# A change to a kernel

A Trainium2 kernel in raw Bass. Each change is traced through the code before it is run; then its result is given, and at the end why.

## The inputs

The reference program's inputs, by name, type and shape:

~~~text
L0_attn_a_u: float32 [16, 256, 128]
L0_attn_a_A_log: float32 [64]
L0_attn_a_D: float32 [128]
L0_attn_a_C_re: float32 [128, 64]
L0_attn_a_C_im: float32 [128, 64]
L0_attn_a_log_dt: float32 [128]
L0_attn_b_W_attn: float32 [768, 128]
L0_attn_b_W_proj: float32 [128, 512]
L0_ffn_Wg: float32 [128, 8]
L0_ffn_bg: float32 [8]
L0_ffn_W1: float32 [8, 128, 256]
L0_ffn_b1: float32 [8, 256]
L0_ffn_W2: float32 [8, 256, 128]
L0_ffn_b2: float32 [8, 128]
~~~

## The kernel

This version passes the check below. Parts that the changes do not touch are left out, as marked.

~~~python
import math
from contextlib import ExitStack
from dataclasses import dataclass
import numpy as np
import concourse.bass as bass
from concourse import mybir
F32 = mybir.dt.float32
F16 = mybir.dt.float16
U32 = mybir.dt.uint32
I32 = mybir.dt.int32
ALU = mybir.AluOpType
ACT = mybir.ActivationFunctionType
AX_X = mybir.AxisListType.X
P = 128
BATCH, SEQ, D = 16, 256, 128
HALVES = SEQ // P
TILES = BATCH * HALVES
STATES = 64
EXPERTS, HIDDEN = 8, 256
HBLK = HIDDEN // P
HEADS, SETS = 16, 4
HD = D // HEADS
EPS = 1e-5
FREQ = 2 * SEQ
BANK = 512
QUARTER = 64
QUARTERS = SEQ // QUARTER
GROUPS = D // 4
# ... lines 29 to 31 left out
CONV_TILES = CONV_BATCHES * HALVES
FFN_TILES = 4
FFN_CHUNKS = TILES // FFN_TILES
CH = FFN_TILES * P
# ... lines 36 to 51 stand in the diff
WSCALE = 64.0
WG_SCALE = 1024.0
W_MIN, W_MAX, B1_MAX = 2.0 ** -3, 2.0 ** 7, 2.0 ** 13
B2_SCALE = 4.0
# ... lines 56 to 60 left out
ROWS = 2 * LANES * HD
def dft_constants():
# ... lines 63 to 67 left out
    cos_last = cos[:P].copy()
# ... lines 69 to 72 left out
    sin_packed = sin.copy()
# ... lines 74 to 78 left out
    def by_sample(m):
        return np.ascontiguousarray(m.T.reshape(HALVES, P, m.shape[0]).transpose(1, 0, 2)).astype(np.float32)
# ... lines 81 to 98 left out
def build_in(nc, dr, out, ctx):
    def sb(name, shape, dt=F32, of=ctx):
        return of.enter_context(nc.sbuf_tensor(name, shape, dt))
    def sem(name):
        return ctx.enter_context(nc.semaphore(name))
    psum = ctx.enter_context(nc.psum_tensor("psum", [P, 8 * BANK], F32))
    def bank(n):
        return psum[:, n * BANK:(n + 1) * BANK]
# ... lines 107 to 115 left out
    normed = sb("normed", [P, TILES, D])
# ... lines 117 to 121 left out
    eye = sb("eye", [P, P])
# ... lines 123 to 128 left out
    w2 = sb("w2_parts", [P, 2, EXPERTS * HBLK, D], F16)
    b2, b2_parts = sb("b2", [EXPERTS, D]), sb("b2_parts", [COMB_ROWS, CH], F16)
    eye_half = sb("eye_half", [P, P], F16)
    wqkv = sb("wqkv", [P, (SETS + 2) * D])
    wqkv_parts = sb("wqkv_parts", [P, 2, SETS + 2, D], F16)
    wproj = sb("wproj", [P, SETS, D])
# ... lines 135 to 142 left out
    with ExitStack() as own:
        w1_whole = sb("w1_whole", [P, EXPERTS, HIDDEN], of=own)
        w2_whole = sb("w2_whole", [P, EXPERTS * HBLK, D], of=own)
        b2_whole = sb("b2_whole", [COMB_ROWS, CH], of=own)
        tap_cols = sb("tap_in", [P, 2 * 2 * GROUPS + QUARTER + 1], of=own)
        skip_d = sb("skip_d", [1, D], of=own)
        folded = sb("folded", [P, 2, 2, BANK], of=own)
# ... lines 150 to 156 left out
        tap_rows = sb("tap_rows", [P, GROUPS // LANES, 2 * QUARTER], of=own)
        ktap = sb("ktap", [P, HALVES, D], of=own)
        khat = sb("khat", [P, 5, D], of=own)
        prod = sb("prod", [P, 2, 4, BANK], of=own)
        yhat = sb("yhat", [P, 2, 4, BANK], of=own)
    with ExitStack() as own:
        at_x = sb("at_x", [P, 2, 2, SEQ], F16, of=own)
# ... lines 164 to 179 stand in the diff
    with ExitStack() as own:
        hidden_whole = sb("hidden_whole", [P, HRING, HBLK, CH], of=own)
        gen_w1 = sb("gen_w1", [P, EXPERTS, HIDDEN], of=own)
        gen_w2 = sb("gen_w2", [P, EXPERTS * HBLK, D], of=own)
    with ExitStack() as own:
        gen_xt = sb("gen_xt", [P, SEQ], of=own)
        gen_qk = sb("gen_qk", [P, SETS + 1, SEQ], of=own)
        gen_v = sb("gen_v", [P, HALVES, D], of=own)
        q_h, k_h = sb("gen_q_head", [HD, SETS, SEQ], of=own), sb("gen_k_head", [HD, SEQ], of=own)
        v_h = sb("gen_v_head", [P, HALVES, HD], of=own)
# ... lines 190 to 195 left out
        o_h = sb("gen_out", [P, SETS * HALVES, HD], of=own)
        gen_tok, gen_rows = sb("gen_out_tokens", [P, SETS * D], of=own), sb("gen_out_rows", [P, SETS * P], of=own)
    BH = BATCH * HEADS
    kept_x = nc.dram_tensor("kept_x", [P, TILES, D], F32, kind="Internal").ap()
    scratch = nc.dram_tensor("qk_parts", [2, ROWS, QUADS, SETS + 2, SEQ], F16, kind="Internal").ap()
    dq = nc.dram_tensor("gen_q", [BH, SETS, HD, SEQ], F32, kind="Internal").ap()
    dk = nc.dram_tensor("gen_k", [BH, HD, SEQ], F32, kind="Internal").ap()
    dv = nc.dram_tensor("gen_v_rows", [BH, SEQ, HD], F32, kind="Internal").ap()
    do = nc.dram_tensor("gen_o", [BH, SETS, SEQ, HD], F32, kind="Internal").ap()
# ... lines 205 to 208 left out
    s_cols, s_small, s_forward, s_taps, s_inverse, s_w1, s_w2, s_expw, s_attw = (sem(n) for n in (
        "landed_tap_cols", "landed_small", "landed_forward", "landed_taps", "landed_inverse", "landed_w1", "landed_w2",
        "landed_expert_rows", "landed_attn_weights"))
    s_x = [sem(f"landed_x{i}") for i in range(CONV_CHUNKS)]
    s_kept, s_stored = sem("kept_x_stored"), sem("out_stored")
# ... lines 214 to 221 left out
    def new_norm(tag):
        return Norm(*(sem(f"{tag}_{n}") for n in ("bn_stats", "bn_aggr", "var_eps", "rstd", "normed")))
    conv_norm, expert_norm, mixed_norm = new_norm("conv"), new_norm("expert"), new_norm("mixed")
    half_ready = sem("minus_half_set")
    dt_ready, z_ready, leaped, weight_zeroed, weight_ready, gridded, gridded_too, powered, tapped = (sem(n) for n in (
        "neg_a_dt", "z_ready", "leaped", "weight_zeroed", "weight_ready", "gridded", "gridded_by_gpsimd", "powered",
        "tapped"))
    ktap_copied, khat_up, khat_copied = sem("ktap_copied"), sem("khat_up"), sem("khat_copied")
    ktap_moved, skip_added = sem("ktap_moved"), sem("skip_added")
    rows_first, rows_second, taps_turned = sem("first_tap_rows"), sem("second_tap_rows"), sem("taps_turned")
    scaled, high_cut, w1_low, w2_low, qkv_low = (sem(n) for n in (
        "weights_scaled", "high_cut", "w1_low_cut", "w2_low_cut", "qkv_low_cut"))
    wg_high, wg_cut, logits_begun = sem("wg_high_cut"), sem("wg_cut"), sem("logits_begun")
    b2_scaled, b2_high, b2_cut = sem("b2_scaled"), sem("b2_high_cut"), sem("b2_cut")
    transformed, multiplied, combined, inverted, conv_out = (sem(n) for n in (
        "transformed", "multiplied", "combined", "inverted", "conv_out"))
    conv_negated, offset_ready, mean_negated, route_offset, conv_normed, fold_first, summed_up, differed = (sem(n) for n in (
        "conv_mean_negated", "offset_ready", "mean_negated", "route_offset", "conv_normed_by_scalar", "first_folded", "fold_sums", "fold_differences"))
    xt_up, xt_copied, xt_high, xt_low, logit_up, routed, gap_exp = (sem(n) for n in (
        "xt_up", "xt_copied", "xt_high", "xt_low", "logits_up", "routed", "gap_exp"))
    combt_up, combt_copied, base_up, based = (sem(n) for n in ("comb_t_up", "comb_t_copied", "base_up", "based"))
    last_down, last_accum = sem("last_expert_down"), sem("last_expert_accumulated")
    hid_up, relued, low_first, low_second, down_up, accum = (sem(n) for n in (
        "hidden_up", "relued", "low_first_half", "low_second_half", "down_up", "accumulated"))
    STEPS = 13
    STACK = 2 * 2 * LANES * 16
    ranged, range_up, counted, count_up, judged = (sem(n) for n in (
        "weight_ranged", "weight_range_up", "counted", "count_up", "judged"))
    zeroed, at_up, at_high, at_low, qkv_up, hi_done, lo_done, v_up, v_copied = (sem(n) for n in (
# ... lines 251 to 258 stand in the diff
    g_pe, g_act, g_dve, g_dma = (sem(n) for n in ("gen_tensor", "gen_scalar", "gen_vector", "gen_dma"))
    l_in, l_p, l_v, l_t, l_a, l_out = (sem(n) for n in (
        "loop_loads", "loop_tensor", "loop_vector", "loop_inverse", "loop_scalar", "loop_stores"))
    IN, PEN, VN, AN, OUTN = 16 * (2 + HALVES), 3, 5, 2, 16 * SETS
# ... lines 263 to 272 left out
    first = Experts(0, False, stream, mixed, hidden_first, hidden_parts_first, w1, w2)
# ... lines 274 to 292 left out
    def vector_norm_tiles(e, norm, i, x, t0, n):
        e.wait_ge(norm.rstd, i + 1)
        for t in range(t0, t0 + n):
            last = e.tensor_scalar(normed[:, t, :], x[:, t, :], meanvar[:, t, 0:1], rstd[:, t:t + 1],
# ... lines 297 to 301 left out
        tiles = range(ch * CONV_TILES, (ch + 1) * CONV_TILES)
# ... lines 303 to 313 left out
    def gpsimd_conv_offset(e, ch):
        tiles = slice(ch * CONV_TILES, (ch + 1) * CONV_TILES)
        e.tensor_scalar(offset[:, tiles], meanvar[:, tiles, 0], -1.0, None, ALU.mult).then_inc(conv_negated, 1)
        e.wait_ge(conv_norm.rstd, ch + 1)
        e.wait_ge(conv_negated, ch + 1)
        e.tensor_tensor(offset[:, tiles], offset[:, tiles], rstd[:, tiles], ALU.mult).then_inc(offset_ready, 1)
# ... lines 320 to 332 left out
    def vector_fold_first(e):
        wait_to_fold(e, 0)
        fold(e, 0, 0, ALU.add).then_inc(fold_first, 1)
        fold(e, 0, 1, ALU.subtract).then_inc(fold_first, 1)
# ... lines 337 to 339 left out
    def vector_fold(e, ch):
        wait_to_fold(e, ch)
        fold(e, ch, 1, ALU.subtract).then_inc(differed, 1)
    def sync_loads(e):
# ... lines 344 to 348 left out
        e.dma_start(eye[:], dr["c_eye"]).then_inc(s_small, 16)
# ... lines 350 to 366 left out
        e.dma_start(wproj[:], dr["w_proj_rows"]).then_inc(s_attw, 16)
# ... lines 368 to 373 left out
    def scalar_taps(e):
        e.wait_ge(s_cols, 16)
        e.activation(neg_a[:], tap_cols[:, 4 * GROUPS + QUARTER:], ACT.Exp)
        e.activation(dt[:], log_dt, ACT.Exp).then_inc(dt_ready, 1)
# ... lines 378 to 381 left out
        for i, (lo, hi) in enumerate(GRIDS):
            if i + 1 == len(GRIDS):
                e.wait_ge(tapped, 1)
                e.copy(tap_rows[:, 0:LANES, :].rearrange("p g l -> p (g l)"), bank(6)).then_inc(rows_first, 1)
            e.wait_ge(gridded, i + 1)
            piece = powers[:, lo:hi, :].rearrange("p n l -> p (n l)")
            e.activation(piece, piece, ACT.Exp).then_inc(powered, 1)
# ... lines 389 to 393 left out
        for i, (lo, hi) in enumerate(((0, 4), (4, 5))):
            e.wait_ge(khat_up, i + 1)
            e.copy(khat[:, lo:hi, :], bank(7 - i)[:, 0:(hi - lo) * P]).then_inc(khat_copied, 1)
    def ktap_move(s, r):
        turned = psum[QUARTER * s:QUARTER * (s + 1), 4 * BANK:6 * BANK]
# ... lines 399 to 408 left out
    def vector_taps(e):
        e.wait_ge(dt_ready, 1)
        e.tensor_scalar(z[:], dt[:], neg_a[:, 0:1], -1.0, ALU.mult, ALU.mult).then_inc(z_ready, 1)
# ... lines 412 to 415 left out
        for j in range(2):
            rows = slice(j * STATES, (j + 1) * STATES)
# ... lines 418 to 425 left out
        e.tensor_copy(tap_rows[:, LANES:, :].rearrange("p g l -> p (g l)"), bank(7)).then_inc(rows_second, 1)
# ... lines 427 to 436 left out
    def tensor_taps(e):
        e.wait_ge(weight_ready, 1)
        for g in range(GROUPS):
# ... lines 440 to 442 left out
            lane, at = g % LANES, g // LANES * 2 * QUARTER
# ... lines 444 to 449 left out
        for half, landed in enumerate((rows_first, rows_second)):
# ... lines 451 to 468 left out
    def scalar_scale(e, whole, source, landed, count):
        e.wait_ge(landed, count)
        e.mul(whole, source, WSCALE).then_inc(scaled, 1)
    def scalar_cut(e, i, whole):
        e.wait_ge(scaled, i + 1)
        e.copy(CUTS[i][1][0], whole).then_inc(high_cut, 1)
    def scalar_conv(e):
# ... lines 476 to 485 left out
        e.mul(wg_parts[:, 0:EXPERTS], wg[:], WG_SCALE).then_inc(wg_high, 1)
        e.mul(b2_whole[:], b2_whole[:], B2_SCALE).then_inc(b2_scaled, 1)
        e.wait_ge(b2_scaled, 1)
        e.copy(b2_parts[:], b2_whole[:]).then_inc(b2_high, 1)
# ... lines 490 to 492 left out
    def gpsimd_cut_biases(e):
        low = slice(COMB, 2 * COMB)
        e.wait_ge(b2_high, 1)
        e.tensor_tensor(b2_parts[low, :], b2_whole[low, :], b2_parts[low, :], ALU.subtract).then_inc(b2_cut, 1)
    def vector_cut_routing(e):
        e.wait_ge(wg_high, 1)
        e.scalar_tensor_tensor(out=wg_parts[:, EXPERTS:], in0=wg[:], scalar=WG_SCALE, in1=wg_parts[:, 0:EXPERTS],
                               op0=ALU.mult, op1=ALU.subtract).then_inc(wg_cut, 1)
    def gpsimd_low_weights(e, i, n):
        flat, (high, low) = CUTS[i]
        share = flat.shape[1] // CONV_CHUNKS
        cols = slice(n * share, (n + 1) * share)
# ... lines 505 to 532 left out
    def gpsimd_combine(e, ch, f):
# ... lines 534 to 537 left out
        e.tensor_tensor(yhat[:, s, f, :], prod[:, f, 0, :], prod[:, f, 1, :], ALU.subtract).then_inc(combined, 1)
# ... lines 539 to 541 left out
    def tensor_inverse(e, ch):
# ... lines 543 to 545 left out
        for h in range(HALVES):
            if ch:
                e.wait_ge(conv_out, HALVES * (ch - 1) + h + 1)
            if ch in APART:
                blocks = ((0, 0), (1, 1)) if h == 0 else ((2, 2), (3, 3))
            else:
                blocks = ((0, 0), (1, 1), (2 + 2 * h, 2), (3 + 2 * h, 3))
# ... lines 553 to 584 left out
        tiles = slice(ch * FFN_TILES, (ch + 1) * FFN_TILES)
# ... lines 586 to 615 left out
    def scalar_xt(e, m, ch):
# ... lines 617 to 620 left out
        e.copy(xt[:, s, :], bank(6)).then_inc(xt_copied, 1)
        if not m.whole:
            e.copy(xt_parts[:, s, 0, :], bank(6)).then_inc(xt_high, 1)
    def gpsimd_xt_low(e, m, ch):
        s = ch % 2
        e.wait_ge(xt_high, m.at + ch + 1)
        e.tensor_tensor(xt_parts[:, s, 1, :], xt[:, s, :], xt_parts[:, s, 0, :], ALU.subtract).then_inc(xt_low, 1)
    def logits_whole(m, ch):
        return m.whole or ch == 1 or (m is first and ch == 0)
    def tensor_logits(e, m, ch):
# ... lines 631 to 639 left out
        for i in range(FFN_TILES):
# ... lines 641 to 644 left out
            else:
                to = bias_bank(m, ch)[:, 2 * i * EXPERTS:2 * (i + 1) * EXPERTS]
# ... lines 647 to 649 left out
    def vector_top(e, m, ch):
# ... lines 651 to 656 left out
        else:
# ... lines 658 to 661 left out
            e.scalar_tensor_tensor(out=logits[:, s], in0=made[:, :, 1], scalar=1.0 / WG_SCALE, in1=logits[:, s],
                                   op0=ALU.mult, op1=ALU.add).then_inc(routed, 1)
# ... lines 664 to 671 left out
        e.tensor_tensor(gap[:, s, :], top[:, s, :, 1], top[:, s, :, 0], ALU.subtract).then_inc(routed, 1)
    def scalar_gap(e, m, ch):
        n, s = m.at + ch, ch % 2
        e.wait_ge(routed, STEPS * n + 4)
        e.activation(gap[:, s, :], gap[:, s, :], ACT.Exp).then_inc(gap_exp, 1)
    def vector_pick(e, m, ch):
        n, s = m.at + ch, ch % 2
        at = STEPS * n
# ... lines 680 to 685 left out
        e.tensor_tensor(wpair[:, s, 1, :], wpair[:, s, 0, :], gap[:, s, :], ALU.mult).then_inc(routed, 1)
# ... lines 687 to 690 left out
    def vector_comb(e, m, ch):
        n, s = m.at + ch, ch % 2
        at = STEPS * n
# ... lines 694 to 700 left out
        if n >= 2:
            e.wait_ge(accum, EXPERTS * (n - 1))
# ... lines 703 to 707 left out
        e.tensor_scalar(comb_y[:, s], comb[:, s], 1.0 if m.whole else 1.0 / WSCALE, None, ALU.mult).then_inc(routed, 1)
        e.wait_ge(routed, at + 11)
        e.tensor_tensor(comb_parts[:, s, 2, :], whole, comb_parts[:, s, 0, :], ALU.subtract).then_inc(routed, 1)
# ... lines 711 to 725 left out
    def scalar_comb_t(e, m, ch):
# ... lines 727 to 730 left out
        if m.whole:
            e.copy(comb_t[:, s, :], bank(6)[0:EXPERTS, :]).then_inc(combt_copied, 1)
        else:
            e.copy(comb_rows[:, s, :], bank(6)[0:COMB_ROWS, 0:P]).then_inc(combt_copied, 1)
# ... lines 735 to 745 left out
    def vector_base(e, m, ch):
# ... lines 747 to 749 left out
        e.scalar_tensor_tensor(out=m.y[:, t0:t0 + FFN_TILES, :], in0=bias_bank(m, ch).rearrange("p (t m) -> p t m", m=D),
                               scalar=1.0 if m.whole else 1.0 / B2_SCALE, in1=m.x[:, t0:t0 + FFN_TILES, :],
                               op0=ALU.mult, op1=ALU.add).then_inc(based, 1)
    def tensor_up(e, m, ch, ex):
# ... lines 754 to 759 left out
        for k in range(HBLK):
# ... lines 761 to 763 left out
            cols = slice(k * P, (k + 1) * P)
            if m.whole:
                e.matmul(bank(u % 4), m.w1[:, ex, cols], xt[:, s, :], start=True, stop=True).then_inc(hid_up, 1)
# ... lines 767 to 771 left out
    def scalar_relu(e, m, ch, ex):
        i = (m.at + ch) * EXPERTS + ex
        r = i % HRING
        scale = 1.0 if m.whole else 1.0 / WSCALE
# ... lines 776 to 785 left out
    def vector_low(e, m, ch, ex):
# ... lines 787 to 789 left out
        e.tensor_tensor(m.hidden_parts[:, r, 1, 0, :], m.hidden[:, r, 0, :], m.hidden_parts[:, r, 0, 0, :],
                        ALU.subtract).then_inc(low_first, 1)
    def gpsimd_low(e, m, ch, ex):
# ... lines 793 to 795 left out
        e.tensor_tensor(m.hidden_parts[:, r, 1, 1, :], m.hidden[:, r, 1, :], m.hidden_parts[:, r, 0, 1, :],
                        ALU.subtract).then_inc(low_second, 1)
# ... lines 798 to 806 left out
    def tensor_down(e, m, ch, ex):
# ... lines 808 to 819 left out
        if i >= 2 and not is_last(m, ch, ex):
            e.wait_ge(accum, i - 1)
# ... lines 822 to 832 left out
    def vector_accumulate(e, m, ch, ex):
# ... lines 834 to 838 left out
        else:
            e.wait_ge(accum, i)
# ... lines 841 to 850 left out
        last.then_inc(accum, 1)
# ... lines 852 to 855 left out
    def vector_mixed_stats(e, ch):
        e.wait_ge(accum, EXPERTS * (ch + 1))
# ... lines 858 to 868 left out
    def vector_range(e, step):
# ... lines 870 to 884 left out
        elif step == EXPERTS + 2:
            e.wait_ge(ranged, EXPERTS + 2)
            e.wait_ge(counted, 3)
            e.tensor_scalar(within[:], extents[:], W_MIN * WSCALE, None, ALU.is_ge).then_inc(ranged, 1)
            e.wait_ge(ranged, EXPERTS + 3)
            e.scalar_tensor_tensor(out=within[:, 4:5], in0=extents[:, 4:5], scalar=W_MAX * WSCALE, in1=within[:, 4:5],
                                   op0=ALU.is_le, op1=ALU.mult)
            e.scalar_tensor_tensor(out=within[:, 0:3], in0=extents[:, 0:3], scalar=W_MAX * WSCALE, in1=within[:, 0:3],
                                   op0=ALU.is_le, op1=ALU.mult)
# ... lines 894 to 898 left out
    def tensor_range(e):
        e.wait_ge(based, 2 * FFN_CHUNKS)
        e.wait_ge(ranged, EXPERTS + 1)
        for n in range(4):
            last = e.transpose(bank(7)[0:1, n * P:(n + 1) * P], extent[:, n:n + 1], eye[:])
        last.then_inc(range_up, 1)
    def at_bank(b):
        return 7 if b == 0 else 6
    def tensor_at_x(e, b):
        e.wait_ge(mixed_norm.out, HALVES * b // FFN_TILES + 1)
        if b == 0:
            e.wait_ge(based, FFN_CHUNKS - 1)
        elif b == 2:
# ... lines 912 to 930 stand in the diff
    def qkv_sets(j):
        return range(2 * j, min(2 * j + 2, SETS + 1))
    def tensor_qk(e, b, j):
# ... lines 934 to 944 left out
        to = bank(qkv_bank(b, j))
        for n, g in enumerate(qkv_sets(j)):
            for i, (w_part, x_part) in enumerate(PRODUCTS):
                last = e.matmul(to[:, n * SEQ:(n + 1) * SEQ], wqkv_parts[:, w_part, g, :], at_x[:, b % 2, x_part, :],
                                start=(i == 0), stop=(i == len(PRODUCTS) - 1))
        last.then_inc(qkv_up, 1)
    def qk_places(b, j, part):
        if j < 2:
            return parts[:, b % 2, part, 2 * j:2 * j + 2, :]
        blocks = parts[:, b % 2].rearrange("p h g t -> p (h g) t")
        at = (KEYS, SETS + 2 + SWAPPED) if part == 0 else (SWAPPED, SETS + 2 + KEYS)
        return blocks[:, at[0]:at[1] + 1:at[1] - at[0], :]
# ... lines 957 to 960 left out
    def scalar_qk_high(e, b, j):
        e.wait_ge(qkv_up, 3 * b + j + 1)
        e.mul(qk_places(b, j, 0), qk_source(b, j), 1.0 / WSCALE).then_inc(hi_done, 1)
    def vector_qk_high(e, b, j):
# ... lines 965 to 967 left out
        e.tensor_scalar(qk_places(b, j, 0), qk_source(b, j), 1.0 / WSCALE, None, ALU.mult).then_inc(hi_done, 1)
    def vector_qk_low(e, b, j):
        e.wait_ge(hi_done, 3 * b + j + 1)
        high = qk_places(b, j, 0) if j < 2 else parts[:, b % 2, 0, KEYS:KEYS + 1, :].to_broadcast([P, 2, SEQ])
        e.scalar_tensor_tensor(out=qk_places(b, j, 1), in0=qk_source(b, j), scalar=1.0 / WSCALE, in1=high, op0=ALU.mult,
                               op1=ALU.subtract).then_inc(lo_done, 1)
    def sync_stack(e, b):
# ... lines 975 to 978 left out
        for c in range(QUADS):
            e.dma_start(scratch[s].rearrange("(p h) c g t -> p h c (g t)", h=2)[:, :, c],
                        parts[c * SLOT:(c + 1) * SLOT, s].rearrange("p h g t -> p h (g t)")).then_inc(s_parts[s], 16)
        e.wait_ge(s_parts[s], 64 * (b // 2 + 1))
        if b >= 2:
            e.wait_ge(scored, STEPS_B * (b - 1))
        for lane in range(LANES):
            rows = scratch[s, 2 * HD * lane:2 * HD * (lane + 1)]
            for twice in range(2):
                at = slice(SLOT * lane + 2 * HD * twice, SLOT * lane + 2 * HD * (twice + 1))
                e.dma_start(qstack[at, s].rearrange("p c g t -> p c (g t)"),
                            rows[:, :, 0:SETS, :].rearrange("p c g t -> p c (g t)")).then_inc(s_stack[s], 16)
                e.dma_start(kstack[at, s], rows[:, :, KEYS + twice, :]).then_inc(s_stack[s], 16)
    def tensor_v(e, b):
        s = b % 2
        if b == 0:
            e.wait_ge(combt_copied, FFN_CHUNKS)
        elif b + 1 < BATCH:
# ... lines 997 to 1020 stand in the diff
        b, c, t = step_of(n)
        s, to = b % 2, psum[:, TILE * (n % 2):TILE * (n % 2 + 1)]
        if n >= 2:
            e.wait_ge(exped, n - 1)
        elif n == 1:
            e.wait_ge(relued, HBLK * EXPERTS * FFN_CHUNKS)
            e.wait_ge(accum, EXPERTS * FFN_CHUNKS - LAG)
        else:
# ... lines 1029 to 1111 stand in the diff
            e.scalar_tensor_tensor(out=in_bounds[:], in0=rd, scalar=RDEN_MAX, in1=in_bounds[:], op0=ALU.is_le,
                                   op1=ALU.mult).then_inc(in_count, 1)
        else:
            e.scalar_tensor_tensor(out=in_bounds[:], in0=rd, scalar=RDEN_MIN, in1=in_bounds[:], op0=ALU.is_ge,
                                   op1=ALU.mult).then_inc(in_count, 1)
    def project_bank(b):
        return bank(6) if b + 1 < BATCH else bank(7)
    def tensor_project(e, b, h):
# ... lines 1120 to 1122 left out
        elif b + 3 == BATCH and h == 0:
            e.wait_ge(v_copied, BATCH - 1)
        elif b + 3 == BATCH:
            e.wait_ge(attn_done, HALVES * b + 1)
        elif b + 2 == BATCH and h == 0:
            e.wait_ge(routed, STEPS * FFN_CHUNKS + 1)
        elif b + 2 == BATCH:
            e.wait_ge(attn_done, HALVES * b + 1)
# ... lines 1131 to 1137 stand in the diff
        tile = HALVES * b + h
        e.wait_ge(projected, tile + 1 if b + 1 < BATCH else HALVES * (b + 1))
        if b == 0:
            e.wait_ge(s_kept, 16 * CONV_CHUNKS)
        e.tensor_tensor(stream[:, tile, :], project_bank(b)[:, h * P:(h + 1) * P], mixed[:, tile, :], ALU.add)\
# ... lines 1143 to 1150 left out
    def tensor_count(e):
        e.wait_ge(combt_copied, 2 * FFN_CHUNKS)
        e.wait_ge(counted, 1)
        e.transpose(bank(6)[0:1, 0:P], good[:, 1:2], eye[:])
        e.wait_ge(ranged, EXPERTS + 1)
        e.transpose(bank(6)[0:1, P:2 * P], extent[:, 4:5], eye[:]).then_inc(count_up, 1)
# ... lines 1157 to 1360 left out
                    elif ex in (2, 3, 4):
                        vector_qk_low(e, 1, ex - 2)
        for due in TAIL:
            vector_accumulate(e, first, *due)
# ... lines 1365 to 1372 stand in the diff
        for ch in range(FFN_CHUNKS):
            for ex in range(EXPERTS):
                gpsimd_low(e, first, ch, ex)
                if ch == 0 and ex in WEIGHTS_BESIDE:
# ... lines 1377 to 1380 left out
                if ch + 1 < FFN_CHUNKS:
                    gpsimd_route(e, first, ch + 1, routing_step(ch + 1, ex))
                if ch in (1, 2) and ex == 3:
                    gpsimd_mixed_rstd(e, ch - 1)
# ... lines 1385 to 1397 stand in the diff
                    tensor_up(e, second, ch, ex)
                if (ch, ex) == (0, 0):
                    e.wait_ge(attn_done, HALVES * (BATCH - 1))
                    tensor_comb_t(e, second, 0)
# ... lines 1402 to 1419 left out
    def scalar_second(e):
        e.wait_ge(scored, LAST)
# ... lines 1422 to 1428 left out
    def vector_second(e):
        for ch in range(FFN_CHUNKS):
            for ex in range(EXPERTS):
                vector_low(e, second, ch, ex)
                if (ch, ex) == (0, 0):
                    vector_turn(e, LAST // 4 - 1)
# ... lines 1435 to 1473 left out
    def sync_store_last(e):
        for t in range(0, FFN_TILES, FFN_TILES // 2):
            if t == 0:
                e.wait_ge(last_accum, FFN_TILES // 2)
            else:
                e.wait_ge(accum, 2 * EXPERTS * FFN_CHUNKS)
            at = slice(TILES - FFN_TILES + t, TILES - FFN_TILES // 2 + t)
            e.dma_start(out_tiles[:, at, :], mixed[:, at, :]).then_inc(s_stored, 16)
    def sync_store(e, m, ch, stored_of):
        t0 = ch * FFN_TILES
        e.wait_ge(accum, EXPERTS * (m.at + ch + 1))
        e.dma_start(out_tiles[:, t0:t0 + FFN_TILES, :], mixed[:, t0:t0 + FFN_TILES, :]).then_inc(stored_of, 16)
    LAST = BATCH * STEPS_B
    STARTS = [divmod(n, STEPS_B) for n in range(LAST)]
    def tensor_beside(e, b, at):
# ... lines 1489 to 1496 left out
        if b + 1 == BATCH:
            if at == 0:
                e.wait_ge(v_copied, BATCH)
# ... lines 1500 to 1503 left out
                tensor_project(e, b - 1, at // 10)
    def tensor_attention(e):
        for n in range(LAST):
# ... lines 1507 to 1516 stand in the diff
                e.wait_ge(down_up, EXPERTS * FFN_CHUNKS)
            scalar_exp(e, n)
            if n == LAST - STEPS_B:
                scalar_xt(e, second, 0)
            elif n == LAST - STEPS_B + 6:
# ... lines 1522 to 1533 left out
        if b and at in (6 if b + 1 < BATCH else 9, 10):
# ... lines 1535 to 1558 left out
    def vector_attention(e):
        for n in range(LAST):
# ... lines 1561 to 1563 left out
    def gpsimd_attention(e):
        for n in range(LAST):
            b, at = STARTS[n]
            if at == 3 and b % 2 == 0 and b // 2 + 2 < FFN_CHUNKS:
                gpsimd_mixed_rstd(e, b // 2 + 2)
            if at == 3 and b % 2 and b >= 3:
                gpsimd_route_rstd(e, second, (b - 3) // 2)
# ... lines 1571 to 1576 stand in the diff
    def tensor_general_experts(e, m, weights_landed):
        e.wait_ge(g_weights, weights_landed)
        for ch in range(FFN_CHUNKS):
            tensor_xt(e, m, ch)
# ... lines 1581 to 1593 left out
    def vector_general_experts(e, m):
        for ch in range(FFN_CHUNKS):
# ... lines 1596 to 1602 left out
            if m is gen_first:
                e.wait_ge(accum, EXPERTS * (m.at + ch + 1))
# ... lines 1605 to 1611 left out
    def sync_general(e):
# ... lines 1613 to 1615 left out
        e.wait_ge(accum, GEN)
        e.wait_ge(mixed_norm.out, 2 * FFN_CHUNKS)
        e.dma_start(gen_masked[:], dr["c_masked"]).then_inc(g_dma, 16)
        for b in range(BATCH):
            heads = slice(b * HEADS, (b + 1) * HEADS)
            e.wait_ge(g_act, 2 * (b + 1))
            for g in range(SETS):
                e.dma_start(dq[heads, g], gen_qk[:, g, :]).then_inc(g_dma, 16)
            e.dma_start(dk[heads], gen_qk[:, SETS, :]).then_inc(g_dma, 16)
            for h in range(HALVES):
                e.dma_start(dv[heads, h * P:(h + 1) * P, :].rearrange("n t d -> t n d"),
                            gen_v[:, h, :].rearrange("t (n d) -> t n d", d=HD)).then_inc(g_dma, 16)
# ... lines 1628 to 1641 left out
        for t in range(TILES):
# ... lines 1643 to 1645 left out
            for n in range(HEADS):
                e.dma_start(
                    gen_tok[:].rearrange("p (g l c d) -> p g l c d", g=SETS, l=LANES, d=HD)[:, :, n % LANES, n // LANES, :],
                    do[b * HEADS + n, :, h * P:(h + 1) * P, :].rearrange("g t d -> t g d")).then_inc(g_dma, 16)
# ... lines 1650 to 1655 left out
    def tensor_general(e):
        tensor_general_experts(e, gen_first, 32)
        e.wait_ge(accum, GEN)
# ... lines 1659 to 1697 left out
        for t in range(TILES):
            e.wait_ge(g_dma, 16 + WROTE * BATCH + 16 * HEADS * (t + 1))
# ... lines 1700 to 1709 left out
    def scalar_general(e):
        scalar_general_experts(e, gen_first)
        e.wait_ge(accum, GEN)
        for b in range(BATCH):
            e.wait_ge(g_pe, 2 * b + 1)
            e.copy(gen_xt[:], psum[:, 0:SEQ]).then_inc(g_act, 1)
# ... lines 1716 to 1724 left out
        with e.Fori(0, BH) as i:
# ... lines 1726 to 1731 left out
            e.copy(turned_w[:].rearrange("p g n -> p (g n)"), psum[:, SETS * BANK:2 * SETS * BANK]).then_inc(l_a, 1)
        for t in range(TILES):
            e.wait_ge(g_pe, 2 * BATCH + 2 * t + 1)
            e.copy(gen_rows[:], psum[:, 0:SETS * P]).then_inc(g_act, 1)
        e.wait_ge(g_dve, TILES)
        scalar_general_experts(e, gen_second)
    def vector_general(e):
# ... lines 1739 to 1741 left out
        with e.Fori(0, BH) as i:
# ... lines 1743 to 1750 left out
            e.tensor_scalar(shift[:], peak[:], -SCALE, None, ALU.mult).then_inc(l_v, 1)
# ... lines 1752 to 1754 left out
            e.tensor_tensor(weights[:], weights[:], inv_total[:].rearrange("p (n a) -> p n a", a=1).to_broadcast(
                [P, SETS * HALVES, SEQ]), ALU.mult).then_inc(l_v, 1)
            e.wait_ge(l_p, i * PEN + 3)
            e.tensor_copy(o_h[:], psum[:, 0:SETS * HALVES * HD].rearrange("p (n d) -> p n d", d=HD)).then_inc(l_v, 1)
        for t in range(TILES):
            e.wait_ge(g_pe, 2 * BATCH + 2 * t + 2)
            e.tensor_tensor(stream[:, t, :], psum[:, BANK:BANK + D], mixed[:, t, :], ALU.add).then_inc(g_dve, 1)
# ... lines 1762 to 1769 left out
    def unless_good(e, body, found):
        e.wait_ge(accum, MAIN)
# ... lines 1772 to 1824 left out
def kernel(**inputs):
# ... lines 1826 to 1845 left out
    blocks = np.zeros((3, FFN_TILES, EXPERTS, FFN_TILES, D), np.float32)
# ... lines 1847 to 1858 left out
~~~

## The check

Each version is built for the chip and then run in the instruction-level simulator with its race detector on. The run must end, and the outputs must be finite and agree with the reference within bounds. A version can fail by a data race, a semaphore race, a deadlock, NaN or inf, wrong values, a read of memory that it has not written, or a refusal by the build. The simulator fills memory that was never written with NaN and refuses most reads of bytes that still belong to an earlier tile.

## Change 1, to the kernel above

~~~diff
--- before.py
+++ after.py
@@ -36,16 +36,19 @@
 QUADS, LANES = 4, 4
 SLOT = 32
 SCALE = 1.0 / math.sqrt(HD)
-PAIRS = SETS // 2
 TILE = 3 * BANK
-BOTH = None
-STEPS_Q = (((0, 0, 0), (1, 0, 0), (2, 1, BOTH)),
-           ((2, 0, 0), (3, 0, 0), (0, 1, BOTH)),
-           ((1, 1, BOTH), (3, 1, BOTH), (0, 0, 1)),
-           ((1, 0, 1), (2, 0, 1), (3, 0, 1)))
-SUMS_Q = ((0, 0, 1), (1, 0, 2), (1, 1, 2), (0, 1, 3))
+EARLY, LATE, ACROSS = range(3)
+BLK = P // 2
+STEPS_Q = (((EARLY, 0, 0), (EARLY, 1, BANK), (LATE, 2, 2 * BANK)),
+           ((EARLY, 2, 0), (EARLY, 3, BANK), (LATE, 0, 2 * BANK)),
+           ((ACROSS, 0, 0), (ACROSS, 2, BANK), (LATE, 1, 2 * BANK), (LATE, 3, 2 * BANK + SETS * BLK)),
+           ((ACROSS, 1, 0), (ACROSS, 3, BANK)))
+COLS_Q = (2 * BANK + SETS * BLK, 2 * BANK + SETS * BLK, 3 * BANK, 2 * BANK)
+SUMS_Q = (EARLY, ACROSS, LATE)
 STEPS_B = 4 * QUADS
-PROBS = 7
+SUMS_B = len(SUMS_Q) * QUADS
+MASKS_Q = 3
+PROBS = 8
 KEYS, SWAPPED = SETS, SETS + 1
 RDEN_MIN, RDEN_MAX = 1e-15, 1e25
 MASKED = -1e38
@@ -164,16 +167,16 @@
         parts = sb("parts", [P, 2, 2, SETS + 2, SEQ], F16, of=own)
         qstack = sb("qstack", [P, 2, QUADS, SETS, SEQ], F16, of=own)
         kstack = sb("kstack", [P, 2, QUADS, SEQ], F16, of=own)
-        vstack = sb("vstack", [P, 2, HALVES, 2 * HD + HEADS * SLOT], of=own)
+        vstack = sb("vstack", [P, 2, 3, HEADS, HALVES, 2 * HD], of=own)
         with ExitStack() as inner:
             sb("prob_first_steps", [P, 2, TILE], of=inner)
             hidden_first = sb("hidden_first", [P, HRING, HBLK, CH], of=inner)
             hidden_parts_first = sb("hidden_parts_first", [P, HRING, 2, HBLK, CH], F16, of=inner)
         prob = sb("prob", [P, PROBS, TILE], of=own)
         o_tok = sb("o_tok", [P, 2, BANK], of=own)
-        o_norm = sb("o_norm", [P, PAIRS, 2 * 2 * LANES, SLOT], of=own)
+        o_norm = sb("o_norm", [P, HALVES, 2 * 2 * LANES, SLOT], of=own)
         rden = sb("rden", [P, 2, QUADS, 2 * 2 * LANES, 2], of=own)
-        o_rows = sb("o_rows", [P, PAIRS, HALVES, 2, P], of=own)
+        o_rows = sb("o_rows", [P, HALVES, SETS, P], of=own)
     with ExitStack() as own:
         hidden_second = sb("hidden_second", [P, HRING, HBLK, CH], of=own)
         hidden_parts_second = sb("hidden_parts_second", [P, HRING, 2, HBLK, CH], F16, of=own)
@@ -251,8 +254,8 @@
         "v_zeroed", "at_x_up", "at_x_high", "at_x_low", "qkv_up", "qk_high", "qk_low", "v_up", "v_copied"))
     s_parts = [sem(f"parts_stored{i}") for i in range(2)]
     s_stack = [sem(f"stack_landed{i}") for i in range(2)]
-    scored, exped, masked, weighed = (sem(n) for n in (
-        "scored", "exped", "masked", "weighed"))
+    scored, exped, half_masked, masked, weighed = (sem(n) for n in (
+        "scored", "exped", "second_half_masked", "masked", "weighed"))
     turned, inverted_den, o_normed, rows_up, in_count, projected, attn_done = (sem(n) for n in (
         "out_turned", "den_inverted", "out_normed", "rows_turned", "range_counted", "projected", "attn_done"))
     g_stream, g_weights = sem("gen_stream_landed"), sem("gen_weights_landed")
@@ -912,19 +915,21 @@
             e.wait_ge(accum, EXPERTS * FFN_CHUNKS - 1)
         else:
             e.wait_ge(v_copied, max(1, b - 1))
-        for h in range(HALVES):
-            last = e.transpose(bank(at_bank(b))[:, h * P:(h + 1) * P], normed[:, HALVES * b + h, :], eye[:])
+        for at, h in ((0, 1), (P, 1), (P + BLK, 0)):
+            last = e.transpose(bank(at_bank(b))[:, at:at + P], normed[:, HALVES * b + h, :], eye[:])
         last.then_inc(at_up, 1)
+    def at_source(b):
+        return bank(at_bank(b))[:, BLK:BLK + SEQ]
     def scalar_at_x_high(e, b):
         e.wait_ge(at_up, b + 1)
-        e.copy(at_x[:, b % 2, 0, :], bank(at_bank(b))[:, 0:SEQ]).then_inc(at_high, 1)
+        e.copy(at_x[:, b % 2, 0, :], at_source(b)).then_inc(at_high, 1)
     def vector_at_x_high(e, b):
         e.wait_ge(at_up, b + 1)
         e.wait_ge(v_up, b - 1)
-        e.tensor_copy(at_x[:, b % 2, 0, :], bank(at_bank(b))[:, 0:SEQ]).then_inc(at_high, 1)
+        e.tensor_copy(at_x[:, b % 2, 0, :], at_source(b)).then_inc(at_high, 1)
     def vector_at_x_low(e, b):
         e.wait_ge(at_high, b + 1)
-        e.tensor_tensor(at_x[:, b % 2, 1, :], bank(at_bank(b))[:, 0:SEQ], at_x[:, b % 2, 0, :], ALU.subtract)\
+        e.tensor_tensor(at_x[:, b % 2, 1, :], at_source(b), at_x[:, b % 2, 0, :], ALU.subtract)\
          .then_inc(at_low, 1)
     def qkv_bank(b, j):
         return (6, 7, 6)[j] if b == 0 else 6
@@ -997,24 +1002,35 @@
             e.wait_ge(lo_done, 3 * (b + 2))
         else:
             e.wait_ge(attn_done, HALVES * (BATCH - 2))
-        for h in range(HALVES):
+        places = [(slice(0, P), P, ACROSS)]
+        places += [(slice(BLK * half, BLK * (half + 1)), P * half + BLK * kind, kind) for kind in (EARLY, LATE)
+                   for half in range(HALVES)]
+        for rows, first_token, kind in places:
             for i, (w_part, x_part) in enumerate(PRODUCTS):
-                last = e.matmul(bank(6)[:, h * P:(h + 1) * P], at_x[:, s, x_part, h * P:(h + 1) * P],
+                last = e.matmul(bank(6)[rows, kind * P:(kind + 1) * P],
+                                at_x[:, s, x_part, first_token:first_token + rows.stop - rows.start],
                                 wqkv_parts[:, w_part, SETS + 1, :], start=(i == 0), stop=(i == len(PRODUCTS) - 1))
         last.then_inc(v_up, 1)
-    def v_places(b):
-        return vstack[:, b % 2, :, 2 * HD:].rearrange("p h (n r) -> p h n r", r=SLOT)[:, :, :, 0:HD]
-    def v_source():
-        return bank(6)[:, 0:HALVES * D].rearrange("p (h n d) -> p h n d", n=HEADS, d=HD)
+    def v_moves(b):
+        source = bank(6)[:, 0:3 * D].rearrange("p (k n d) -> p k n d", n=HEADS, d=HD)
+        places = vstack[:, b % 2, :, :, :, 0:HD]
+        for half in range(HALVES):
+            rows = slice(BLK * half, BLK * (half + 1))
+            yield places[rows, 0:2, :, half], source[rows, 0:2]
+        yield places[:, ACROSS, :, 0], source[:, ACROSS]
     def scalar_v_first(e):
         e.wait_ge(v_up, 1)
-        e.wait_ge(zeroed, 3)
-        e.mul(v_places(0), v_source(), 1.0 / WSCALE).then_inc(v_copied, 1)
+        e.wait_ge(zeroed, 4)
+        for place, source in v_moves(0):
+            last = e.mul(place, source, 1.0 / WSCALE)
+        last.then_inc(v_copied, 1)
     def vector_v(e, b):
         e.wait_ge(v_up, b + 1)
         if b >= 2:
-            e.wait_ge(weighed, STEPS_B * (b - 1))
-        e.tensor_scalar(v_places(b), v_source(), 1.0 / WSCALE, None, ALU.mult).then_inc(v_copied, 1)
+            e.wait_ge(weighed, SUMS_B * (b - 1))
+        for place, source in v_moves(b):
+            last = e.tensor_scalar(place, source, 1.0 / WSCALE, None, ALU.mult)
+        last.then_inc(v_copied, 1)
     def step_of(n):
         return n // STEPS_B, n // 4 % QUADS, n % 4
     def tensor_scores(e, n):
@@ -1029,83 +1045,104 @@
             e.wait_ge(relued, HBLK * EXPERTS * FFN_CHUNKS - 1)
         if n % STEPS_B == 0:
             e.wait_ge(s_stack[s], STACK * (b // 2 + 1))
-        for i, (lane, keys, pair) in enumerate(STEPS_Q[t]):
+        for kind, lane, col in STEPS_Q[t]:
             at = slice(SLOT * lane, SLOT * (lane + 1))
-            if keys == 0:
-                queries = qstack[at, s, c, 2 * pair:2 * pair + 2, :].rearrange("p g (h q) -> p h g q", q=P)
-            else:
-                queries = qstack[at, s, c, :, P:SEQ]
-            last = e.matmul(to[:, i * BANK:(i + 1) * BANK], kstack[at, s, c, keys * P:(keys + 1) * P], queries, start=True,
-                            stop=True)
+            queries = qstack[at, s, c].rearrange("p g (h l q) -> p h l g q", h=HALVES, q=BLK)
+            if kind == ACROSS:
+                last = e.matmul(to[:, col:col + BANK], kstack[at, s, c, P:2 * P], queries[:, 0], start=True, stop=True)
+                continue
+            for half in range(HALVES):
+                rows = slice(BLK * half, BLK * (half + 1))
+                key = P * half + BLK * kind
+                if kind == EARLY:
+                    moving, place = queries[:, half], to[rows, col:col + BANK]
+                else:
+                    moving, place = queries[:, half, 1], to[rows, col:col + SETS * BLK]
+                last = e.matmul(place, kstack[at, s, c, key:key + BLK], moving, start=True, stop=True)
         last.then_inc(scored, 1)
     def scalar_exp(e, n):
         if n >= PROBS:
-            q, t = divmod(n - PROBS, 4)
-            e.wait_ge(weighed, 4 * q + (3 if t < 2 else 4))
+            e.wait_ge(weighed, len(SUMS_Q) * ((n - PROBS) // 4 + 1))
         e.wait_ge(scored, n + 1)
-        e.activation(prob[:, n % PROBS, :], psum[:, TILE * (n % 2):TILE * (n % 2 + 1)], ACT.Exp, scale=SCALE)\
+        cols = COLS_Q[n % 4]
+        e.activation(prob[:, n % PROBS, 0:cols], psum[:, TILE * (n % 2):TILE * (n % 2) + cols], ACT.Exp, scale=SCALE)\
          .then_inc(exped, 1)
-    def gpsimd_masked(e, kept, second_keys):
-        sign = -1 if second_keys else 1
-        return e.affine_select(kept, kept, [[0, kept.shape[1]], [0, 2], [sign, P]], ALU.is_ge, 0.0, base=0,
-                               channel_multiplier=-sign)
+    def gpsimd_masked(e, kept, half):
+        sign = 1 if half else -1
+        return e.affine_select(kept, kept, [[0, n] for n in kept.shape[1:-1]] + [[sign, BLK]], ALU.is_ge, 0.0,
+                               base=BLK * half, channel_multiplier=-sign)
+    def mask_place(m):
+        q, t = divmod(m, MASKS_Q)
+        held = prob[:, (4 * q + t) % PROBS]
+        if t < 2:
+            return held.rearrange("p (n l g q) -> p n l g q", n=3, l=2, q=BLK)[:, :, 0]
+        return held[:, 2 * BANK:3 * BANK].rearrange("p (g q) -> p g q", q=BLK)
+    def gpsimd_second_half_mask(e, m):
+        q, t = divmod(m, MASKS_Q)
+        e.wait_ge(exped, 4 * q + t + 1)
+        gpsimd_masked(e, mask_place(m), 0).then_inc(half_masked, 1)
+    def gpsimd_first_half_mask(e, m):
+        e.wait_ge(half_masked, m + 1)
+        gpsimd_masked(e, mask_place(m), 1).then_inc(masked, 1)
     def gpsimd_mask(e, n):
-        t = n % 4
-        blocks = prob[:, n % PROBS, :].rearrange("p (n g q) -> p n g q", g=2, q=P)
-        e.wait_ge(exped, n + 1)
-        if t < 2:
-            gpsimd_masked(e, blocks[:, 0:3:2], False)
-            gpsimd_masked(e, blocks[:, 4:6], True).then_inc(masked, 1)
-        elif t == 2:
-            gpsimd_masked(e, blocks[:, 0:4], True)
-            gpsimd_masked(e, blocks[:, 4:5], False).then_inc(masked, 1)
+        q, t = divmod(n, 4)
+        if t < MASKS_Q:
+            m = MASKS_Q * q + t
+            gpsimd_second_half_mask(e, m)
+            if m:
+                gpsimd_first_half_mask(e, m - 1)
+    def weights_of(q, kind, lane):
+        t, col = next((t, at) for t, held in enumerate(STEPS_Q) for of, head, at in held if (of, head) == (kind, lane))
+        return prob[:, (4 * q + t) % PROBS, col:col + (SETS * BLK if kind == LATE else BANK)]
+    def tensor_weigh(e, q, kind, last_of_quad):
+        b, c = divmod(q, QUADS)
+        if kind == EARLY:
+            if c == 0:
+                e.wait_ge(v_copied, b + 1)
+            if q == 0:
+                e.wait_ge(accum, EXPERTS * FFN_CHUNKS)
+            else:
+                e.wait_ge(turned, q)
+            e.wait_ge(masked, MASKS_Q * q + 2)
+        elif kind == ACROSS:
+            e.wait_ge(exped, 4 * (q + 1))
         else:
-            gpsimd_masked(e, blocks[:, 0:5:2], False).then_inc(masked, 1)
-    def weights_of(n, lane, keys, pair):
-        t, i = next((t, i) for t, banks in enumerate(STEPS_Q) for i, held in enumerate(banks)
-                    if held[:2] == (lane, keys) and held[2] in (pair, BOTH))
-        ring = prob[:, (n + t) % PROBS, i * BANK:(i + 1) * BANK]
-        return ring if keys == 0 else ring[:, pair * SEQ:(pair + 1) * SEQ]
-    def tensor_weigh(e, n):
-        b, c, t = step_of(n)
-        keys, pair, needs = SUMS_Q[t]
-        if n % STEPS_B == 0:
-            e.wait_ge(v_copied, b + 1)
-        if n == 0:
-            e.wait_ge(accum, EXPERTS * FFN_CHUNKS)
-        elif t == 0:
-            e.wait_ge(turned, n // 4)
-        e.wait_ge(masked, n - t + needs + 1)
-        to = bank(7) if keys == 0 else bank(7)[:, SEQ:2 * SEQ]
+            e.wait_ge(masked, MASKS_Q * (q + 1))
+        to = bank(7)[:, SETS * BLK:BANK] if kind == LATE else bank(7)
         for lane in range(LANES):
-            first = SLOT * (c * LANES + lane) + 2 * HD * (1 - pair)
-            last = e.matmul(to[SLOT * lane:SLOT * (lane + 1)], vstack[:, b % 2, keys, first:first + SLOT],
-                            weights_of(n - t, lane, keys, pair), start=(t == 0), stop=(t == 3))
+            last = e.matmul(to[SLOT * lane:SLOT * (lane + 1)],
+                            vstack[:, b % 2, kind, c * LANES + lane].rearrange("p h r -> p (h r)"),
+                            weights_of(q, kind, lane), start=(kind == EARLY), stop=last_of_quad)
         last.then_inc(weighed, 1)
     def vector_turn(e, t):
         b, c, _ = step_of(4 * t)
         r = t % 2
-        e.wait_ge(weighed, 4 * (t + 1))
-        e.transpose(o_tok[:, r, :], bank(7)).then_inc(turned, 1)
-        heads = o_tok[:, r, :].rearrange("p (n i r) -> p n i r", i=PAIRS, r=2 * HD)
+        e.wait_ge(weighed, len(SUMS_Q) * (t + 1))
+        by_token = bank(7).rearrange("p (l g t) -> p g l t", l=2, t=BLK)
+        e.transpose(o_tok[:, r, :].rearrange("p (g l t) -> p g l t", l=2, t=BLK), by_token).then_inc(turned, 1)
+        heads = o_tok[:, r, :].rearrange("p (n i r) -> p n i r", i=HALVES, r=2 * HD)
         e.wait_ge(turned, t + 1)
         e.reciprocal(rden[:, b % 2, c], heads[:, :, :, HD]).then_inc(inverted_den, 1)
         e.wait_ge(inverted_den, t + 1)
         e.tensor_tensor(o_norm[:, :, :, HD * c:HD * (c + 1)].rearrange("p i n d -> p n i d"),
                         heads[:, :, :, 0:HD],
                         rden[:, b % 2, c].rearrange("p n (i a) -> p n i a", a=1).to_broadcast(
-                            [P, 2 * 2 * LANES, PAIRS, HD]),
+                            [P, 2 * 2 * LANES, HALVES, HD]),
                         ALU.mult).then_inc(o_normed, 1)
     def vector_rows(e, b):
         e.wait_ge(o_normed, QUADS * (b + 1))
         if b:
             e.wait_ge(projected, HALVES * b)
-        e.transpose(o_rows[:].rearrange("p a h k t -> p (a h k t)"), o_norm[:].rearrange("p a n r -> p (a n r)"))\
+        blocks = o_norm[:, 0].rearrange("p (g l n) r -> p g l (n r)", g=SETS, l=2)
+        rows = o_rows[:, 0].rearrange("p g (l t) -> p g l t", l=2)
+        for late in range(2):
+            e.transpose(rows[:, :, 1 - late], blocks[:, :, late])
+        e.transpose(o_rows[:, 1].rearrange("p g t -> p (g t)"), o_norm[:, 1].rearrange("p n r -> p (n r)"))\
          .then_inc(rows_up, 1)
     def vector_bounds(e, b, upper):
         rd = rden[:, b % 2].rearrange("p g n i -> p (g n i)")
         if b == 0 and not upper:
-            e.wait_ge(zeroed, 3)
+            e.wait_ge(zeroed, 4)
         else:
             e.wait_ge(in_count, 2 * b + upper)
         if upper:
@@ -1131,7 +1168,7 @@
         else:
             e.wait_ge(turned, BATCH * QUADS)
         for g in range(SETS):
-            last = e.matmul(project_bank(b)[:, h * P:(h + 1) * P], o_rows[:, g // 2, h, g % 2, :], wproj[:, g, :],
+            last = e.matmul(project_bank(b)[:, h * P:(h + 1) * P], o_rows[:, 1 - h, g, :], wproj[:, g, :],
                             start=(g == 0), stop=(g == SETS - 1))
         last.then_inc(projected, 1)
     def vector_attended(e, b, h):
@@ -1365,8 +1402,10 @@
     def gpsimd_clear(e):
         e.memset(vstack[:], 0.0).then_inc(zeroed, 1)
         e.wait_ge(zeroed, 1)
-        ones = vstack[:, :, :, 2 * HD:].rearrange("p s h (n r) -> p s h n r", r=SLOT)
-        e.memset(ones[:, :, :, :, HD:HD + 1], 1.0).then_inc(zeroed, 1)
+        e.memset(vstack[:, :, ACROSS, :, 0, HD:HD + 1], 1.0)
+        for half in range(HALVES):
+            e.memset(vstack[BLK * half:BLK * (half + 1), :, 0:2, :, half, HD:HD + 1], 1.0).then_inc(zeroed, 1)
+            e.wait_ge(zeroed, 2 + half)
         e.memset(in_bounds[:], 1.0).then_inc(zeroed, 1)
     WEIGHTS_BESIDE = {0: (0, 2), 1: (1, 1), 2: (0, 3), 3: (1, 2), 4: (1, 3)}
     def gpsimd_first(e):
@@ -1385,13 +1424,12 @@
                 if ch == 1 and ex >= EXPERTS - CONV_CHUNKS:
                     gpsimd_low_weights(e, 2, ex - (EXPERTS - CONV_CHUNKS))
     def tensor_second(e):
-        tensor_weigh(e, LAST - 4)
-        tensor_weigh(e, LAST - 3)
+        tensor_weigh(e, LAST // 4 - 1, EARLY, False)
+        tensor_weigh(e, LAST // 4 - 1, LATE, False)
         e.wait_ge(exped, LAST)
         tensor_up(e, second, 0, 0)
-        tensor_weigh(e, LAST - 2)
+        tensor_weigh(e, LAST // 4 - 1, ACROSS, True)
         tensor_up(e, second, 0, 1)
-        tensor_weigh(e, LAST - 1)
         for ch in range(FFN_CHUNKS):
             for ex in range(EXPERTS):
                 if ch or ex >= 2:
@@ -1507,10 +1545,9 @@
             if n > 2:
                 tensor_scores(e, n)
             tensor_beside(e, *STARTS[n])
-            if n >= 4:
-                at = n - n % 4 - 4
-                for i in ((), (0,), (1, 2), (3,))[n % 4]:
-                    tensor_weigh(e, at + i)
+            if n >= 4 and n % 4:
+                kind = SUMS_Q[n % 4 - 1]
+                tensor_weigh(e, n // 4 - 1, kind, kind == SUMS_Q[-1])
     def scalar_attention(e):
         for n in range(LAST):
             if n == 2:
@@ -1571,6 +1608,7 @@
             if n == LAST - STEPS_B + 1:
                 gpsimd_xt_low(e, second, 0)
             gpsimd_mask(e, n)
+        gpsimd_first_half_mask(e, MASKS_Q * QUADS * BATCH - 1)
     MAIN = 2 * FFN_CHUNKS * EXPERTS
     GEN = 3 * FFN_CHUNKS * EXPERTS
     WROTE = 16 * (SETS + 1 + HALVES)
~~~

### Trace

1. Hunks in order.
 - Constants: `PAIRS`, `BOTH` go. `STEPS_Q` now holds (kind, lane, column), with new `COLS_Q`, `SUMS_Q`, `SUMS_B`=12, `MASKS_Q`=3, `PROBS` 7→8.
 - Buffers: `vstack` becomes [P,2,3,16,2,16], `prob` gains a slot, `o_norm` and `o_rows` keep their sizes.
 - Semaphore `half_masked` is added.
 - `tensor_at_x` makes three overlapping transposes; `at_source` reads columns 64:320.
 - `tensor_v`, `v_moves`: bank 6 columns 0:384, three copies.
 - Scores, exp, masks, weigh, turn and rows are rewritten.
 - Projection indexes `1 - h`; `gpsimd_clear` ends at `zeroed` 4.
 - `tensor_second`, `tensor_attention` and `gpsimd_attention` are rescheduled.

2. Space. `vstack` grows from 2·2·528·4 = 8448 to 3072·4 = 12288 bytes, and `prob` by 6144, so 9984 bytes in all. Several allocations are left out (`HRING` too), so the total cannot be formed. The attention group comes to about 107 KiB.
 The inner group overlays `prob` from slot 2 on. The printed fragment before `scalar_exp` waits for `down_up` of all first experts around `n == 2`, and slot 7 is first written at n=7, after it.

3. Token order. The transposes write columns 0:128 (h=1), 128:256 (h=1), 192:320 (h=0). Does a stale overlap survive? Matmuls complete in program order, so columns 64:320 end as h1[64:128], h1[0:64], h0[0:128].
 The old mask kept p≥q on the second keys, so tile 1 is stored in reverse time. Hence new half 0 is the later 128 tokens, earlier block first; half 1 is the first 128 in natural order. The bank's widening to column 320 stays inside the bank that the Q/K products already fill to 512 under the same kind of waits.

4. V. ACROSS writes rows 0:128, columns 256:384 from tokens 128:256. EARLY half 0 takes token 0, half 1 token 128; LATE adds 64. Each output starts at partition 0 or 64, and every group finishes before the next `start`.
 `v_moves` shapes: [64,2,16,8] against [64,2,16,8], then [128,16,8]. Only the last copy increments `v_copied`; ScalarE and VectorE queues are strict FIFO, and the earlier two precede it there.
 Is bank 6 free at columns 256:384? For middle b the wait `lo_done, 3 * (b + 2)` covers Q/K readers of the whole bank; the b=0 neighbours are partly unseen.

5. Clear. `zeroed`: 1 after zeroing, ACROSS ones without increment, 2 and 3 for the halves, 4 for `in_bounds`. Can the ACROSS ones lag? Each Q7 core runs its shares in order, and an instruction completes only when all eight cores are done, per the Trainium skill's GPSIMD page; so 4 covers it. `scalar_v_first` and `vector_bounds` both wait for 4. `vector_v(1)` has no direct wait, but v(1) waits `lo_done` 9, which needs batch 2's transposes, which wait `v_copied` 1.

6. Scores. Step 0: EARLY lanes 0 and 1 in banks 0 and 1, LATE lane 2 in columns 1024:1280. `queries[:, half]` is [32,2,4,64] = 512 columns, `queries[:, half, 1]` 256. `COLS_Q` 1280, 1280, 1536, 1024 matches what each step writes, so exp reads no unwritten column.
 ACROSS pairs first-half keys `P:2 * P` with half 0 queries: causally all allowed.

7. Step 2 puts `(LATE, 1, 2 * BANK)` and `(LATE, 3, 2 * BANK + SETS * BLK)` in one bank. Does the second `start=True` harm the first? It clears bits only, and lane 1's single matmuls accumulate nothing. Yet lanes 1 and 3 are row tiles 32 and 96, and the PSUM page says that different row tiles may not write one bank at once, with error 1004 when they do. The printed code orders them by TensorE program order only; their columns are disjoint. Whether the check's detector models this same-engine case is not shown. This stays open.

8. Masks. `mask_place` for t<2 views [P,3,4,64] at l=0: EARLY diagonals plus LATE columns 1024:1280. For t=2 it is the eight LATE blocks. Half 0 keeps p−q≥0: partitions 64 and up always pass, 0:64 get the reversed causal test. Half 1 keeps 64−p+q≥0: only partitions 64:128 are cut. Two passes on the same bytes are ordered by `half_masked, m + 1`.
 Counts: n=0 second pass m=0; n=1 second 1, first 0; n=2 second 2, first 1, so `masked` 2 after exped 3; n=4 second 3, first 2, so `masked` 3 after exped 5. The last, m=191, is closed by the added call after the loop: `masked` 192.

9. Weighing. Quad 0: n=5 EARLY waits `masked` 2; n=6 ACROSS waits exped 4; n=7 LATE waits `masked` 3, reached after exped 5, while scores 7 already needed exped 6. Exp n=8 into slot 0 waits `weighed` 3, which comes before scores 8 on TensorE. No cycle. In the middle, n=20 waits 3·(12//4+1)=12, which quad 3 supplies at n=17..19. Tail: EARLY 63 waits 191, LATE 192, ACROSS exped 256; `weighed` reaches 192, and turn 63 waits 192.
 `vector_v` waits 12·(b−1), exactly batch b−2.

10. Sums. The stationary is 32 wide; in EARLY and LATE half 0 keys fill r 0:16, half 1 keys 16:32, zeros elsewhere. EARLY with `start` covers all 512 columns; ACROSS adds to half 0's rows; LATE adds to columns 256:512. In ordinary quads `stop` falls on LATE alone, covering half the bank; the skill says that `last_mm` has no observable effect. Between the tail sums `tensor_up` uses banks 0 and 1, not 7.

11. Turn and rows. Input (l g t) is read as g,l,t, so each 64-run holds two whole 32-blocks. `o_norm[:, 0]` splits into g=4, l=2, 64; l=0 goes to position 1, which restores h1[0:128]. Projection h=1 reads index 0, h=0 index 1: right. VectorE transposes with three free dims are new; the skill states the 32×32 block rule and nothing against them. `rows_up` sits on the last of three FIFO transposes.

12. Weighing up. Order, counts, coverage and causal layout all close. Open are step 7's shared bank, a possible bank conflict if row tiles are modelled, and the unformed space total. The riskiest new access is the ring reuse of `prob`, closed by `e.wait_ge(weighed, len(SUMS_Q) * ((n - PROBS) // 4 + 1))`. The forecast is a pass, with the row-tile conflict the leading alternative.

Verdict before the run: it passes the check (chance of passing: 68 in 100).

### Result

The version failed with a data race.

~~~text
PsumBankConflict: PSUM bank conflict (core 0): PE WRITE(psum) and the earlier PE WRITE(psum) both use PSUM bank 2, partitions 0-31, and nothing orders them: the earlier instruction is PE instruction #2176 and engine PE is only synchronized with PE instructions through #2119. PSUM collision: two Tensor Engine matmuls from different row tiles (stationary operands at SBUF partitions 32 and 96, tiling mode 32x64) write the same PSUM bank quadrant (partitions 0-63 and 0-63) without ordering. The PE array runs different row tiles of one tiling mode concurrently; on trn2 this is NRT error 1004 (PSUM_COLLISION) at 4 or more fp32 columns per matmul and silently wrong sums at 1-2 columns.
Prior Instruction I-13285 :  PE Matmult out=[dt.float32@psum_set+1024:[[4096, 64], [1, 256]]] in=[dt.float16@qstack_set+262208:[[8192, 32], [256, 4], [1, 64]], dt.float16@kstack_set+65600:[[2048, 32], [1, 64]]] start_tensor_calc=True stop_tensor_calc=True tile_size=(32, 64) tile_position=(32, 0) 
Current Instruction I-13287 :  PE Matmult out=[dt.float32@psum_set+1280:[[4096, 64], [1, 256]]] in=[dt.float16@qstack_set+786496:[[8192, 32], [256, 4], [1, 64]], dt.float16@kstack_set+196672:[[2048, 32], [1, 64]]] start_tensor_calc=True stop_tensor_calc=True tile_size=(32, 64) tile_position=(96, 0) 
~~~

## Trying a fix

Step 7 found this. The printed writes at psum +1024 and +1280 are `(LATE, 1, 2 * BANK)` and `(LATE, 3, 2 * BANK + SETS * BLK)`, row tiles 32 and 96 in bank 2. Lane 3 needs its own bank: step 3's third is free, but then needs a mask.

~~~diff
--- before.py
+++ after.py
@@ -42,11 +42,11 @@
 STEPS_Q = (((EARLY, 0, 0), (EARLY, 1, BANK), (LATE, 2, 2 * BANK)),
            ((EARLY, 2, 0), (EARLY, 3, BANK), (LATE, 0, 2 * BANK)),
-           ((ACROSS, 0, 0), (ACROSS, 2, BANK), (LATE, 1, 2 * BANK), (LATE, 3, 2 * BANK + SETS * BLK)),
-           ((ACROSS, 1, 0), (ACROSS, 3, BANK)))
-COLS_Q = (2 * BANK + SETS * BLK, 2 * BANK + SETS * BLK, 3 * BANK, 2 * BANK)
+           ((ACROSS, 0, 0), (ACROSS, 2, BANK), (LATE, 1, 2 * BANK)),
+           ((ACROSS, 1, 0), (ACROSS, 3, BANK), (LATE, 3, 2 * BANK)))
+COLS_Q = (2 * BANK + SETS * BLK,) * 4
 SUMS_Q = (EARLY, ACROSS, LATE)
 STEPS_B = 4 * QUADS
 SUMS_B = len(SUMS_Q) * QUADS
-MASKS_Q = 3
+MASKS_Q = 4
 PROBS = 8
 KEYS, SWAPPED = SETS, SETS + 1
@@ -1077,5 +1077,5 @@
         if t < 2:
             return held.rearrange("p (n l g q) -> p n l g q", n=3, l=2, q=BLK)[:, :, 0]
-        return held[:, 2 * BANK:3 * BANK].rearrange("p (g q) -> p g q", q=BLK)
+        return held[:, 2 * BANK:2 * BANK + SETS * BLK].rearrange("p (g q) -> p g q", q=BLK)
     def gpsimd_second_half_mask(e, m):
         q, t = divmod(m, MASKS_Q)
~~~

Every lane of a step now has its own bank, and exp reads exactly the 1280 written columns. Masks become four per quad: `masked` ends at 256 through the added last call, and LATE waits for 4(q+1), which needs only exped 4q+5. No buffer grows. The run stopped early in attention, so later faults may be hidden: the partial `stop` in `tensor_weigh`, the new transposes, or batch handovers in left-out lines. A pass is likelier than not. Chance of passing: 70 in 100.

The patched version passed the check.

The run confirms the cure: lanes 1 and 3 now write different banks in different steps. The patched version was not run on a chip. It gives up the shared LATE bank and the unmasked last step, so each quad takes four mask pairs. "needs only exped 4q+5" fails for the last quad: `masked` 256 comes from the call after the loop, behind exped 256.

## Why change 1 failed

The rule that decides is on the Trainium skill's PSUM page: different row tiles may not access one bank at the same time, and software must synchronise them. Collisions go by bank and 32-partition quadrant, so disjoint columns do not help. Before the change, `to[:, i * BANK:(i + 1) * BANK]` gave every lane of a step its own bank.

A run on a chip would be expected to go wrong too: the skill page records error 1004 for this case at four or more fp32 columns per matmul, and these have 256. No run on a chip of this version is shown.

The trace in hindsight. Step 7 found the exact pair and the rule, then left the matter open because "Whether the check's detector models this same-engine case is not shown", and step 12 ranked it below a pass. The check runs a race detector and fails a version by a data race, and the page leaves it to software to synchronise row tiles, so an unordered pair should have been forecast to fail. Step 12 also named the ring reuse of `prob` the riskiest new access, when the shared bank was.

Step 3's remark that matmuls complete in program order was used for transposes with 128-partition operands, where no row tiles differ, so it holds there. Step 5 has a false link: the transposes of batch 2 take the branch `elif b == 2:`, which waits for `accum`, not for `v_copied` 1. It is batch 1's transposes that wait for `v_copied` 1, through `max(1, b - 1)`; `lo_done` 9 and v(1) need them too, so the step's conclusion stands. Step 9's counts hold for the failing version. The patched version shifts the `masked` counts and keeps those of `weighed`. Step 2's total stays unformed, but the passing run shows that the buffers fit, since the patch changes no buffer size.

To carry over. When a change packs several small matmuls into one PSUM bank, compare the start partitions of their stationary operands: different row tiles of one tiling mode in one bank and quadrant need a wait or an explicit drain between them or separate banks, even with disjoint columns.
